# Transformer decoder layer with self-attention, cross-attention, MLP and non-local term

A Trainium2 kernel in raw Bass, and a series of changes to it. Each change is traced through the code, then its result is given.

The kernel runs in phases, each with its own buffers, semaphores and one program per engine: a non-local phase that leaves `m2t` and `cb` in DRAM, attention phases, and an MLP phase that adds the non-local product to its result. Sixteen batches are handled one by one in the non-local phase and two per block elsewhere, with the first and last blocks peeled off a `Fori` loop. Each fp32 operand of `product` is split into a rounded high part and a low remainder, and `product` accumulates three matmuls in PSUM. Within a phase, order between engines and transfers comes from counted semaphore waits, and each `Room` clears its semaphores when its phase is left.

## The inputs

The reference program's inputs, by name, type and shape:

~~~text
x: float32 [16, 256, 512]
ctx_2048: float32 [16, 256, 512]
mask_1x1xSxS2_fc1: float32 [1, 1, 256, 256]
mask_Bx1xSxS2_ff1: float32 [16, 1, 256, 256]
L0_xattn_ln1_s: float32 [512]
L0_xattn_ln1_b: float32 [512]
L0_xattn_w_qkv: float32 [512, 1536]
L0_xattn_b_qkv: float32 [1536]
L0_xattn_w_ao: float32 [512, 512]
L0_xattn_b_ao: float32 [512]
L0_xattn_ln2_s: float32 [512]
L0_xattn_ln2_b: float32 [512]
L0_xattn_w_q: float32 [512, 512]
L0_xattn_b_q: float32 [512]
L0_xattn_w_kv: float32 [512, 1024]
L0_xattn_b_kv: float32 [1024]
L0_xattn_w_co: float32 [512, 512]
L0_xattn_b_co: float32 [512]
L0_xattn_ln3_s: float32 [512]
L0_xattn_ln3_b: float32 [512]
L0_xattn_w1: float32 [512, 2048]
L0_xattn_b1: float32 [2048]
L0_xattn_w2: float32 [2048, 512]
L0_xattn_b2: float32 [512]
L1_xattn_theta_w: float32 [128, 256]
L1_xattn_theta_b: float32 [128]
L1_xattn_phi_w: float32 [128, 256]
L1_xattn_phi_b: float32 [128]
L1_xattn_g_w: float32 [128, 256]
L1_xattn_g_b: float32 [128]
L1_xattn_w_w: float32 [256, 128]
L1_xattn_w_b: float32 [256]
L1_xattn_bn_gamma: float32 [256]
L1_xattn_bn_beta: float32 [256]
L1_xattn_bn_mean: float32 [256]
L1_xattn_bn_var: float32 [256]
~~~

## The kernel

This version passes the check below. Parts that the changes do not touch are left out, as marked.

~~~python
from contextlib import ExitStack
import numpy as np
import concourse.bass as bass
import concourse.mybir as mybir
F32 = mybir.dt.float32
F32R = mybir.dt.float32r
ALU = mybir.AluOpType
ACT = mybir.ActivationFunctionType
P = 128
B, S, H = 16, 256, 512
NH, HD = 16, 32
KT = H // P
TPB = S // P
BPB = 2
TOK = BPB * S
TT = TOK // P
NB = B // BPB
HPG = P // HD
NG = BPB * KT
FF = 4 * H
FT = FF // P
CI = 128
EPS = 1e-5
BIG = 3.0e38
DMA = 16
# ... lines 26 to 32 left out
def f32(ap):
    return ap.bitcast(F32)
def column(ap):
    return ap.rearrange("(t p) -> p t", p=P)
def across(ap):
    n = ap.shape[0]
    return ap.rearrange("(a n) -> a n", a=1).broadcast_to([P, n])
def product(pe, out, stationary, moving, first, last):
    (sh, sl), (mh, ml) = stationary, moving
    pe.matmul(out, sh, mh, start=first, stop=False)
    pe.matmul(out, sh, ml, start=False, stop=False)
    return pe.matmul(out, sl, mh, start=False, stop=last)
# ... lines 45 to 57 left out
class Room:
    def __init__(self, nc, stack, tag):
        self.nc, self.stack, self.tag, self.all_sems = nc, stack, tag, []
    def sb(self, name, shape, dtype=F32):
        return self.stack.enter_context(self.nc.sbuf_tensor(f"{self.tag}_{name}", shape, dtype))
    def ps(self, name, shape):
        return self.stack.enter_context(self.nc.psum_tensor(f"{self.tag}_{name}", shape, F32))
    def sem(self, name):
        self.all_sems.append(self.stack.enter_context(self.nc.semaphore(f"{self.tag}_{name}")))
        return self.all_sems[-1]
    def sems(self, name, n):
        return [self.sem(f"{name}{k}") for k in range(n)]
    def block(self):
        self.stack.callback(self.clear)
        return self.stack.enter_context(self.nc.Block())
    def clear(self):
        nums = sorted(sem.num for sem in self.all_sems)
        starts = [n for n in nums if n - 1 not in nums]
        stops = [n + 1 for n in nums if n + 1 not in nums]
        for start, stop in zip(starts, stops):
            self.nc.gpsimd.sem_clear(range(start, stop))
def make_identity(pool, ident, made):
    pool.memset(ident[:, :], 0.0).then_inc(made, 1)
    pool.wait_ge(made, 1)
    pool.affine_select(out=ident[:, :], in_=ident[:, :], compare_op=ALU.not_equal, fill=1.0, base=0,
                       pattern=[[-1, P]], channel_multiplier=1).then_inc(made, 1)
def nonlocal_phase(nc, a, m2t_dram, cb_dram):
    OC = S // P
    with ExitStack() as stack:
        r = Room(nc, stack, "N")
        ident = r.sb("ident", [P, P])
# ... lines 89 to 106 left out
        ctx_h = r.sb("ctx_h", [P, 2, OC, H], F32R)
        ctx_l = r.sb("ctx_l", [P, 2, OC, H], F32R)
        pg = r.sb("pg", [P, 2, KT, 2 * CI])
        pgt = r.sb("pgt", [P, 2, CI])
        m1t = r.sb("m1t", [P, 2, S])
        m2t = r.sb("m2t", [P, 2, OC * S])
        cb = r.sb("cb", [P, 2, OC])
        big = r.ps("big", [P, 4, 512])
        small = r.ps("small", [P, 4, 512])
        ld_c, made = r.sem("ld_c"), r.sem("made")
        po, fixed = r.sem("po"), r.sem("fixed")
        pe_prep = r.sem("pe_prep")
        wh_done, wl_done, ws_done, wt_done = (r.sem(n) for n in ("wh_done", "wl_done", "ws_done", "wt_done"))
        ld = r.sems("ld", 2)
        split_h, split_l = r.sem("split_h"), r.sem("split_l")
        mm_pg, mm_1, mm_2, mm_3, mm_b = (r.sem(n) for n in ("mm_pg", "mm_1", "mm_2", "mm_3", "mm_b"))
        ev_pg, ev_1, ev_2, ev_3, ev_b = (r.sem(n) for n in ("ev_pg", "ev_1", "ev_2", "ev_3", "ev_b"))
        st = r.sems("st", 2)
        block = r.block()
        ctx_d = a["ctx"].rearrange("b (t p) n -> b p t n", p=P)
        CONSTS = 12
        def steps(eng, step):
            step(1, 1)
            step(2, 0)
            with eng.Fori(1, B // 2 - 1) as i:
                step(i * 2 + 1, 1)
                step(i * 2 + 2, 0)
            step(B - 1, 1)
        @block.sync
        def _(sp):
            def small_load(dst, src):
                sp.dma_start(dst, src, allow_slow_non_contiguous=True).then_inc(ld_c, DMA)
            small_load(raw_pg[:, 0, :], a["phi_w"])
            small_load(raw_pg[:, 1, :], a["g_w"])
            for b in range(2):
                sp.dma_start(ctx[:, b, :, :], ctx_d[b]).then_inc(ld[b], DMA)
            small_load(theta[:, :], a["theta_w"])
            small_load(raw_w[:, :, :], a["w_w"].rearrange("(t p) c -> p t c", p=P))
            for k, n in enumerate(("bn_gamma", "bn_beta", "bn_mean", "bn_var", "w_b")):
                small_load(bn[:, k, :], column(a[n]))
            small_load(pg_bias[:, 0:CI], across(a["phi_b"]))
            small_load(pg_bias[:, CI:], across(a["g_b"]))
            sp.dma_start(theta_b[:, :], column(a["theta_b"]), allow_slow_non_contiguous=True).then_inc(ld_c, DMA)
            def load(b, par):
                wait(sp, split_l, b - 1)
                sp.dma_start(ctx[:, par, :, :], ctx_d[b]).then_inc(ld[par], DMA)
            def store(b, par):
                sp.wait_ge(ev_3, b + 1)
                sp.dma_start(m2t_dram[b], m2t[:, par, :]).then_inc(st[par], DMA)
                sp.wait_ge(ev_b, b + 1)
                sp.dma_start(cb_dram[b], cb[:, par, :]).then_inc(st[par], DMA)
            load(2, 0)
            with sp.Fori(1, B // 2 - 1) as i:
                load(i * 2 + 1, 1)
                store(i * 2 - 2, 0)
                load(i * 2 + 2, 0)
                store(i * 2 - 1, 1)
            load(B - 1, 1)
            for n in range(4):
                store(B - 4 + n, n % 2)
            for par in range(2):
                sp.wait_ge(st[par], 2 * DMA * (B // 2))
        @block.gpsimd
        def _(pool):
            make_identity(pool, ident, made)
            pool.memset(half[:, :], -0.5).then_inc(po, 1)
            pool.wait_ge(ld_c, CONSTS * DMA)
            pool.wait_ge(po, 1)
            pool.tensor_scalar(ve[:, :], bn[:, 3, :], EPS, None, ALU.add).then_inc(po, 1)
            pool.wait_ge(po, 2)
            pool.tensor_tensor(inv[:, :], ve[:, :], half[:, :], ALU.pow).then_inc(po, 1)
        @block.tensor
        def _(pe):
            pe.wait_ge(made, 2)
            pe.wait_ge(ld_c, CONSTS * DMA)
            for w in range(2):
                for t in range(OC):
                    last = pe.transpose(big[:, t, w * CI:(w + 1) * CI], raw_pg[:, w, t * P:(t + 1) * P], ident[:, :])
            last.then_inc(pe_prep, 1)
            pe.wait_ge(ws_done, OC)
            for t in range(OC):
                last = pe.transpose(small[:, 0, t * P:(t + 1) * P], w_s[:, t, :], ident[:, :])
            last.then_inc(pe_prep, 1)
            pe.wait_ge(wl_done, 1)
            pe.wait_ge(wt_done, 1)
            def phi_g(b, par, m):
                if m == 0:
                    pe.wait_ge(split_l, b + 1)
                    wait(pe, ev_pg, 2 * b - 2)
                out = big[:, 2 * par + m // 2, (m % 2) * S:(m % 2 + 1) * S]
                for t in range(OC):
# ... lines 198 to 223 left out
            def step(b, par):
                phi_g(b, par, 0)
                phi_g(b, par, 1)
                chain_1(b - 1, 1 - par)
                phi_g(b, par, 2)
                chain_2(b - 1, 1 - par)
                phi_g(b, par, 3)
                chain_3(b - 1, 1 - par)
# ... lines 232 to 238 left out
        def _(act):
            act.wait_ge(pe_prep, 1)
            act.activation(pg_h[:, :, :], big[:, 0:OC, 0:2 * CI], ACT.Copy).then_inc(wh_done, 1)
            def hi(b, par):
                act.wait_ge(ld[par], (b - par) * (DMA // 2) + DMA)
                wait(act, mm_pg, 2 * b - 2)
                act.activation(ctx_h[:, par, :, :], ctx[:, par, :, :], ACT.Copy).then_inc(split_h, 1)
            def out(b, par):
                act.wait_ge(mm_1, b + 1)
                act.activation(pgt[:, par, :], small[:, 0, 0:CI], ACT.Copy).then_inc(ev_1, 1)
                act.wait_ge(mm_2, b + 1)
                act.activation(m1t[:, par, :], small[:, 1, 0:S], ACT.Copy).then_inc(ev_2, 1)
                act.wait_ge(mm_3, b + 1)
                wait(act, st[par], (b - par) * DMA)
                act.activation(m2t[:, par, :], small[:, 2, :], ACT.Copy).then_inc(ev_3, 1)
            def step(b, par):
                if not (isinstance(b, int) and b == B - 1):
                    hi(b + 1, 1 - par)
                out(b - 1, 1 - par)
            hi(0, 0)
            hi(1, 1)
            steps(act, step)
            out(B - 1, 1)
# ... lines 262 to 286 left out
            def add_bias(b, par):
                for n in range(2):
                    dve.wait_ge(mm_pg, 2 * b + (n + 1))
                    wait(dve, mm_1, b - 1)
                    dve.tensor_tensor(pg[:, par, 2 * n:2 * n + 2, :],
                                      big[:, 2 * par + n, :].rearrange("p (m c) -> p m c", m=2),
                                      pg_bias[:, :].unsqueeze(1).to_broadcast([P, 2, 2 * CI]), ALU.add).then_inc(ev_pg, 1)
# ... lines 294 to 297 left out
            def step(b, par):
                if not (isinstance(b, int) and b == B - 1):
                    lo(b + 1, 1 - par)
                add_bias(b, par)
                bias(b - 1, 1 - par)
# ... lines 303 to 307 left out
def attention_phase(nc, tag, rows, context, mask, weights, biases, out_bias, ln_s, ln_b, out):
    cross = context is not None
    with ExitStack() as stack:
# ... lines 311 to 413 left out
        PER_BLOCK = NG + sum(len(a_) + len(b_) for a_, b_ in (in_slot(g, False, False) for g in range(NG)))
        X, E, Q, K_ = ([(c, n, 1) for n in range(4)] for c in "xeqk")
        if cross:
            BEFORE = [*E[:2], "split 1", "statistics", *E[2:], "normalise", "bias 1", *K_[:2], *X, "split 0", "fold 0",
                      "bias 0", "bias 2", Q[0], "scores", "split 2", Q[1], K_[2], "split 3", "maxima", K_[3]]
        else:
            BEFORE = ["statistics", "split 0", "normalise", *X, "fold 0", "bias 0", "split 1", Q[0], "fold 1", "bias 1",
                      "fold 2", "bias 2", K_[0], "scores", "split 2", K_[1], Q[1], "split 3", "maxima"]
        AFTER = [("o", 2, -1), ("o", 3, -1)]
# ... lines 423 to 429 left out
        def phase(eng, before, slot, after):
            units = Units()
            for step in BEFORE:
                if isinstance(step, tuple):
                    before["unit"]((step, units.take()))
                else:
                    name, *part = step.split()
                    if name in before:
                        before[name](*map(int, part))
            def body(blk, first, last):
                for g in range(NG):
                    pre, post = in_slot(g, first, last)
                    pre = [(u, units.take()) for u in pre]
                    pv = None if first and g == 0 else units.take()
                    slot(blk, g, first, last, pre, pv, [(u, units.take()) for u in post])
            body(0, True, False)
            with eng.Fori(1, NB - 1) as i:
                units.enter(i - 1, PER_BLOCK)
                body(i, False, False)
            units.leave(NB - 2)
            body(NB - 1, False, True)
            after(units.take(), [(u, units.take()) for u in AFTER])
        @block.sync
        def _(sp):
            def const(dst, src, sem=ld_c):
                sp.dma_start(dst, src, allow_slow_non_contiguous=True).then_inc(sem, DMA)
            def load_weights(c):
                raw, loaded, _ = raw_of(c)
                for t in range(KT):
                    if place[c] == 3:
                        sp.wait_ge(w_lo, t + 1)
                        if fold[order[0]]:
                            sp.wait_ge(folded, 1)
                    sp.dma_start(raw[:, t, :], weights[c][t * P:(t + 1) * P, :]).then_inc(loaded[t], DMA)
            def load_rows(blk, first):
                for t in range(TT):
                    if not first:
                        sp.wait_ge(x_lo, (blk - 1) * TT + (t + 1))
                    sp.dma_start(x[:, t, :], xd[blk * TT + t]).then_inc(ld_x[t], DMA)
            def load_context(blk, t):
                wait(sp, e_lo, blk * TT + (t - 1))
                sp.dma_start(e[:, t % 2, :], ed[blk * TT + t]).then_inc(ld_e[t % 2], DMA)
            def load_mask(blk, b):
                sp.wait_ge(biased, ((blk - 1) * NG + (b + 1) * KT) * HPG * TPB)
                sp.dma_start(mk[:, b, :, :], md[blk * BPB + b]).then_inc(ld_m[b], DMA)
            def load_res(blk, t):
                wait(sp, st_y[t % 2], (blk * 2 + t // 2) * DMA)
                sp.dma_start(res[:, t % 2, :], xd[blk * TT + t]).then_inc(ld_r[t % 2], DMA)
            def store(blk, t):
                sp.wait_ge(y_ok, blk * TT + (t + 1))
                sp.dma_start(yd[blk * TT + t], res[:, t % 2, :]).then_inc(st_y[t % 2], DMA)
            if cross:
# ... lines 482 to 497 left out
            for b in range(n_mask):
                sp.dma_start(mk[:, b, :, :], md[b]).then_inc(ld_m[b], DMA)
            load_weights(order[3])
            load_res(0, 0)
            load_res(0, 1)
            def body(blk, first, last):
                if not last:
                    load_rows(blk + 1, False)
                    if cross:
                        load_context(blk + 1, 0)
                        load_context(blk + 1, 1)
                if cross and not first:
                    load_mask(blk, 1)
                if not first:
                    store(blk - 1, 0)
                    load_res(blk - 1, 2)
                if cross and not last:
                    load_context(blk + 1, 2)
                if not first:
                    store(blk - 1, 1)
                    load_res(blk - 1, 3)
                if cross and not last:
                    load_context(blk + 1, 3)
                if not first:
                    store(blk - 1, 2)
                    load_res(blk, 0)
                    store(blk - 1, 3)
                    load_res(blk, 1)
                if cross and not last:
                    load_mask(blk + 1, 0)
            body(0, True, False)
            with sp.Fori(1, NB - 1) as i:
                body(i, False, False)
            body(NB - 1, False, True)
            store(NB - 1, 0)
            load_res(NB - 1, 2)
            store(NB - 1, 1)
            load_res(NB - 1, 3)
            store(NB - 1, 2)
            store(NB - 1, 3)
            for n in range(2):
                sp.wait_ge(st_y[n], DMA * (B * TPB // 2))
        @block.gpsimd
        def _(pool):
            def deviations(blk):
                pool.wait_ge(ln_mv, blk + 1)
                pool.tensor_tensor(ve[:, :], mv[:, :, 1], eps[:, :], ALU.add).then_inc(ln_ve, 1)
                pool.wait_ge(ln_ve, blk + 1)
                pool.tensor_tensor(rstd[:, :], ve[:, :], half[:, :], ALU.pow).then_inc(ln_rs, 1)
            def add_bias(blk, t):
                pool.wait_ge(ld_r[t % 2], (blk * 2 + (t // 2 + 1)) * DMA)
                pool.tensor_tensor(res[:, t % 2, :], res[:, t % 2, :], o_bias[:, :], ALU.add).then_inc(res_ok, 1)
            def addend(blk, b):
                n = blk * n_mask + (b + 1)
                whole = lambda c: big_one[:, c:c + 1].unsqueeze(2).to_broadcast([P, TPB, S])
                pool.wait_ge(ld_m[b], (blk + 1) * DMA)
                pool.tensor_tensor(ma[:, b, :, :], mk[:, b, :, :], whole(0), ALU.subtract).then_inc(m1_ok, 1)
                pool.wait_ge(m1_ok, n)
                pool.tensor_tensor(ma[:, b, :, :], ma[:, b, :, :], whole(1), ALU.mult).then_inc(m_ok, 1)
            make_identity(pool, ident, made)
            for tile, value in ((half[:, :], -0.5), (eps[:, :], EPS), (big_one[:, 0:1], 1.0), (big_one[:, 1:2], 10000.0)):
                pool.memset(tile, value).then_inc(half_ok, 1)
            pool.wait_ge(half_ok, 4)
            deviations(0)
            for b in range(n_mask):
                addend(0, b)
            pool.wait_ge(ld_c, n_consts * DMA)
            add_bias(0, 0)
            add_bias(0, 1)
            def body(blk, first, last):
                if cross and not first:
                    addend(blk, 1)
                if not last:
                    deviations(blk + 1)
                if not first:
                    add_bias(blk - 1, 2)
                    add_bias(blk - 1, 3)
                    add_bias(blk, 0)
                    add_bias(blk, 1)
                if cross and not last:
                    addend(blk + 1, 0)
            body(0, True, False)
            with pool.Fori(1, NB - 1) as i:
                body(i, False, False)
            body(NB - 1, False, True)
            add_bias(NB - 1, 2)
            add_bias(NB - 1, 3)
        @block.tensor
        def _(pe):
# ... lines 587 to 603 left out
            def steps_of(item, blk, first):
# ... lines 605 to 608 left out
                def transposes():
                    occupy(unit, bank, blk)
                    if kind == "x":
                        pe.wait_ge(ln_x, tb * TT + (n + 1))
                    else:
                        pe.wait_ge(ld_e[n % 2], (tb * 2 + (n // 2 + 1)) * DMA)
# ... lines 615 to 623 left out
                sh, sl = {"q": (xt_h, xt_l), "k": (et_h, et_l), "v": (et_h, et_l), "o": (ct_h, ct_l)}[kind]
                def step(t):
                    if t == 0:
                        occupy(unit, bank, blk)
                        if first:
                            pe.wait_ge(w_lo, (place[part] + 1) * KT)
                        if kind == "q":
                            pe.wait_ge(x_lo, (tb + 1) * TT)
                        elif kind == "k":
                            pe.wait_ge(src_lo, (tb + 1) * TT)
                        elif kind == "v":
                            pe.wait_ge(src_lo, tb * TT + (n + 1))
                        else:
                            pe.wait_ge(c_lo, tb * NG + (n // TPB + 1) * KT)
                    w = (w_h[:, t, wcols], w_l[:, t, wcols])
                    if kind in "qk":
                        last = product(pe, o, w, (sh[:, t, :], sl[:, t, :]), t == 0, t == KT - 1)
                    else:
                        last = product(pe, o, (sh[:, t, cols], sl[:, t, cols]), w, t == 0, t == KT - 1)
                    if t == KT - 1:
                        last.then_inc(done, 1)
# ... lines 645 to 690 left out
            def older():
                for b in range(2):
                    kind, n, rel = in_bank[b]
                    in_bank[b] = kind, n, rel - 1
# ... lines 695 to 713 left out
            def after(pv, items):
                older()
                for j in range(HPG):
                    turn(NB - 1, NG - 1, j)
                weigh(NB - 1, NG - 1, pv[0], NB, -1)
                run(items, NB, False)
# ... lines 720 to 722 left out
            def split_weights(c):
                raw, loaded, count = raw_of(c)
                if c == order[0]:
                    act.wait_ge(lns_ok, 1)
                for t in range(KT):
                    act.wait_ge(loaded[t], count)
                    act.activation(w_h[:, t, c * H:(c + 1) * H], raw[:, t, :], ACT.Copy,
                                   scale=factor(c, t)).then_inc(w_hi, 1)
# ... lines 731 to 787 left out
            def after(pv, items):
                for j in range(HPG):
                    turned_out(NB - 1, NG - 1, j)
                weighed(NB - 1, NG - 1, pv)
            phase(act, before, slot, after)
        @block.vector
        def _(dve):
            def split_weights(c):
                raw = raw_of(c)[0]
                if c == order[0]:
                    dve.wait_ge(ld_ln, 2 * DMA)
                    dve.tensor_scalar(lns_q[:, :], lns[:, :], scale, None, ALU.mult).then_inc(lns_ok, 1)
                    dve.wait_ge(lns_ok, 1)
                for t in range(KT):
                    dve.wait_ge(w_hi, place[c] * KT + t + 1)
                    hi, lo = f32(w_h[:, t, c * H:(c + 1) * H]), w_l[:, t, c * H:(c + 1) * H]
                    if c < 3 and fold[c]:
                        dve.scalar_tensor_tensor(lo, raw[:, t, :], factor(c, t), hi, ALU.mult, ALU.subtract)\
                           .then_inc(w_lo, 1)
                    else:
                        dve.tensor_tensor(lo, raw[:, t, :], hi, ALU.subtract).then_inc(w_lo, 1)
# ... lines 809 to 894 left out
            def normalise(blk, t):
                if t == 0:
                    dve.wait_ge(ln_rs, blk + 1)
                dve.tensor_scalar(x[:, t, :], x[:, t, :], mv[:, t, 0:1], rstd[:, t:t + 1],
                                  ALU.subtract, ALU.mult).then_inc(ln_x, 1)
# ... lines 900 to 909 left out
            def slot(blk, g, first, last, pre, pv, post):
# ... lines 911 to 934 left out
                if g == 0 and not last:
                    aggregate(blk + 1)
            def after(pv, items):
                weighed(NB - 1, NG - 1, pv)
                for item in items:
                    read(item, NB)
            phase(dve, before, slot, after)
def mlp_phase(nc, rows, w1, b1, w2, b2, ln_s, ln_b, m2t_dram, cb_dram, out):
    with ExitStack() as stack:
# ... lines 944 to 971 left out
        cb = r.sb("cb", [P, BPB, TPB])
        y = r.sb("y", [P, 2, H])
        acc = r.ps("acc", [P, TT, 512])
        hb = r.ps("hb", [P, 2, 512])
        banks = r.ps("banks", [P, 2, 512])
        made, half_ok = r.sem("made"), r.sem("half_ok")
        ld_c, ld_ln = r.sem("ld_c"), r.sem("ld_ln")
        ld_w, ld_x, ld_t, ld_m = r.sems("ld_w", 4), r.sems("ld_x", TT), r.sems("ld_t", TT), r.sem("ld_m")
        ld_b = r.sems("ld_b", BPB)
        ld_m_end = r.sem("ld_m_end")
        st_y = r.sems("st_y", 2)
        w_hi, w_lo, w_lo0 = r.sem("w_hi"), r.sem("w_lo"), r.sem("w_lo0")
        ln_st, ln_mv, ln_ve, ln_rs = (r.sem(f"ln_{n}") for n in ("st", "mv", "ve", "rs"))
        ln_n, ln_g, ln_x = (r.sem(f"ln_{n}") for n in ("n", "g", "x"))
        x_g = r.sem("x_g")
        done, x_hi, x_lo = r.sem("done"), r.sem("x_hi"), r.sem("x_lo")
        h_done, h_act, h_hi, h_lo = (r.sem(n) for n in ("h_done", "h_act", "h_hi", "h_lo"))
        a_done, t_bias, t_ok = r.sem("a_done"), r.sem("t_bias"), r.sem("t_ok")
        t_hi, t_lo, m2_hi, m2_lo, y_ok = (r.sem(n) for n in ("t_hi", "t_lo", "m2_hi", "m2_lo", "y_ok"))
        block = r.block()
        xd = rows.rearrange("b (t p) n -> (b t) p n", p=P)
        yd = out.rearrange("b (t p) n -> (b t) p n", p=P)
        n_consts = 2
        first_chunks = [(1, t, 0) for t in range(KT)]
        slot_chunks = [[(2, f, 0)] + ([(1, f % KT, f // KT + 1)] if f // KT + 1 < KT else []) for f in range(FT)]
        chunks = first_chunks + [c for s in slot_chunks for c in s]
        number = {c: n for n, c in enumerate(chunks)}
        def split(n):
            return (w_lo0, n + 1) if n < len(first_chunks) else (w_lo, n + 1 - len(first_chunks))
        def operands(b, end=False):
            whole = t_sb[:, b * TPB:(b + 1) * TPB, :]
            if end and b == BPB - 1:
                return whole, x[:, 0, :], xt_h[:, 0:TPB, :], xt_l[:, 0:TPB, :], xt_h[:, TPB, :], xt_l[:, TPB, :]
            return whole, m2[:, :], t_h[:, :, :], t_l[:, :, :], m2_h[:, :], m2_l[:, :]
        def parts_of(c):
            m, t, quarter = c
            cols = slice(quarter * 512, (quarter + 1) * 512)
            return (w1_h[:, t, cols], w1_l[:, t, cols]) if m == 1 else (w2_h[:, t, :], w2_l[:, t, :])
        AT = {3: (0, 0), 4: (0, 1), 9: (1, 0), 10: (1, 1)}
        TURNS = [("x", t, 1) for t in range(TT)]
        def read_out(unit, blk):
            kind, n, rel = unit
            if kind == "x":
                return x_lo, (blk + rel) * TT + (n + 1)
            return y_ok, (blk + rel + 1) * TT + (n[0] * TPB + n[1] + 1)
        def phase(eng, before, slot, after):
            units = Units()
            before([(u, units.take()) for u in TURNS])
            def body(blk, first, last):
                for f in range(FT):
                    unit = (("p", AT[f], -1), units.take()) if f in AT and not first else None
                    turns = [(u, units.take()) for u in TURNS] if f == FT - 1 and not last else []
                    slot(blk, f, first, last, unit, turns)
            body(0, True, False)
            with eng.Fori(1, NB - 1) as i:
                units.enter(i - 1, len(AT) + TT)
                body(i, False, False)
            units.leave(NB - 2)
            body(NB - 1, False, True)
            after([(("p", AT[f], -1), units.take()) for f in sorted(AT)])
        @block.sync
        def _(sp):
            def load_chunk(n):
# ... lines 1035 to 1037 left out
                src = w1[t * P:(t + 1) * P, quarter * 512:(quarter + 1) * 512] if m == 1 else w2[t * P:(t + 1) * P, :]
                sp.dma_start(t_sb[:, n % 4, :], src).then_inc(ld_w[n % 4], DMA)
            def load_rows(blk, first):
                for t in range(TT):
                    if not first:
                        sp.wait_ge(x_lo, (blk - 1) * TT + (t + 1))
                    sp.dma_start(x[:, t, :], xd[blk * TT + t]).then_inc(ld_x[t], DMA)
            def load_t(blk, t):
                sp.dma_start(t_sb[:, t, :], xd[blk * TT + t]).then_inc(ld_t[t], DMA)
            def load_m2(blk, b):
                if isinstance(blk, int) and blk * BPB + b == B - 1:
                    sp.wait_ge(x_lo, NB * TT)
                    sp.dma_start(operands(b, True)[1], m2t_dram[B - 1]).then_inc(ld_m_end, DMA)
                else:
                    sp.wait_ge(m2_lo, blk * BPB + (b + 1))
                    sp.dma_start(m2[:, :], m2t_dram[blk * BPB + b]).then_inc(ld_m, DMA)
                sp.wait_ge(y_ok, blk * TT + (b + 1) * TPB)
                sp.dma_start(cb[:, b, :], cb_dram[blk * BPB + b]).then_inc(ld_b[b], DMA)
            def store(blk, b, t):
                sp.wait_ge(y_ok, (blk + 1) * TT + (b * TPB + t + 1))
                sp.dma_start(yd[blk * TT + (b * TPB + t)], y[:, t, :]).then_inc(st_y[t], DMA)
            for n in range(2):
                sp.sem_inc(st_y[n], DMA)
            load_rows(0, True)
            for dst, src in ((ln_scale, across(ln_s)), (ln_shift, across(ln_b))):
# ... lines 1063 to 1065 left out
            for dst, src in ((b1_col, column(b1)), (b2_row, across(b2))):
                sp.dma_start(dst[:, :], src, allow_slow_non_contiguous=True).then_inc(ld_c, DMA)
            load_rows(1, False)
            for n in range(4, len(chunks)):
# ... lines 1070 to 1073 left out
            def body(blk, last):
                if not last:
                    load_rows(blk + 1, False)
                load_m2(blk - 1, 0)
                load_m2(blk - 1, 1)
                for b in range(BPB):
                    for t in range(TPB):
                        store(blk - 1, b, t)
                    for t in range(TPB):
                        load_t(blk, b * TPB + t)
# ... lines 1084 to 1094 left out
        def _(pool):
            def deviations(blk):
                pool.wait_ge(ln_mv, blk + 1)
                pool.tensor_tensor(ve[:, :], mv[:, :, 1], eps[:, :], ALU.add).then_inc(ln_ve, 1)
                pool.wait_ge(ln_ve, blk + 1)
                pool.tensor_tensor(rstd[:, :], ve[:, :], half[:, :], ALU.pow).then_inc(ln_rs, 1)
            def normalise(blk):
                deviations(blk)
                wait_apart(pool, ln_rs, blk + 1)
                for t in range(TT):
                    pool.tensor_scalar(x[:, t, :], x[:, t, :], mv[:, t, 0:1], rstd[:, t:t + 1],
                                       ALU.subtract, ALU.mult).then_inc(ln_n, 1)
                    pool.wait_ge(ln_n, (blk - 1) * TT + (t + 1))
                    pool.tensor_tensor(x[:, t, :], x[:, t, :], ln_scale[:, :], ALU.mult).then_inc(ln_g, 1)
                    pool.wait_ge(ln_g, (blk - 1) * TT + (t + 1))
                    pool.tensor_tensor(x[:, t, :], x[:, t, :], ln_shift[:, :], ALU.add).then_inc(ln_x, 1)
            def add_bias(blk):
                for t in range(TT):
                    pool.wait_ge(ld_t[t], (blk + 1) * DMA)
                    pool.tensor_tensor(t_sb[:, t, :], t_sb[:, t, :], b2_row[:, :], ALU.add).then_inc(t_bias, 1)
            make_identity(pool, ident, made)
            pool.memset(half[:, :], -0.5).then_inc(half_ok, 1)
            pool.memset(eps[:, :], EPS).then_inc(half_ok, 1)
            pool.wait_ge(half_ok, 2)
            deviations(0)
            for n in range(len(first_chunks)):
                hi, lo = parts_of(chunks[n])
                pool.wait_ge(w_hi, n + 1)
                pool.tensor_tensor(lo, t_sb[:, n, :], f32(hi), ALU.subtract).then_inc(w_lo0, 1)
            pool.wait_ge(ld_ln, 2 * DMA)
            pool.wait_ge(ld_c, n_consts * DMA)
            normalise(1)
            add_bias(0)
            with pool.Fori(1, NB - 1) as i:
                normalise(i + 1)
                add_bias(i)
            add_bias(NB - 1)
        @block.tensor
        def _(pe):
# ... lines 1134 to 1138 left out
            def older():
                for b in range(2):
                    if in_bank[b] is not None:
                        kind, n, rel = in_bank[b]
                        in_bank[b] = kind, n, rel - 1
            def turn(item, blk):
                unit, (bank, _) = item
                occupy(unit, bank, blk)
                n, tb = unit[1], blk + unit[2]
                pe.wait_ge(ln_x, tb * TT + (n + 1))
                for f in range(KT):
                    last = pe.transpose(banks[:, bank, f * P:(f + 1) * P], x[:, n, f * P:(f + 1) * P], ident[:, :])
                last.then_inc(done, 1)
            def hidden(blk, f, first):
                n = blk * FT + f
                if f == 0:
                    pe.wait_ge(x_lo, (blk + 1) * TT)
                if first and f % KT == 0:
                    pe.wait_ge(*split(number[(1, KT - 1, f // KT)]))
# ... lines 1158 to 1165 left out
                    pe.wait_ge(*split(number[(2, f, 0)]))
                if f == 0:
                    wait(pe, t_ok, blk * TT)
                pe.wait_ge(h_lo, blk * FT + (f + 1))
                for t in range(TT):
                    rows_ = slice(t * P, (t + 1) * P)
                    last = product(pe, acc[:, t, :], (h_h[:, f % 2, rows_], h_l[:, f % 2, rows_]),
                                   (w2_h[:, f, :], w2_l[:, f, :]), f == 0, f == FT - 1)
                last.then_inc(a_done, 1)
            def last_product(item, blk, end=False):
                unit, (bank, _) = item
                b, o = unit[1]
                tb = blk + unit[2]
                occupy(unit, bank, blk)
                pe.wait_ge(t_lo, tb * BPB + (b + 1))
                pe.wait_ge(m2_lo, tb * BPB + (b + 2))
                _, _, th, tl, mh, ml = operands(b, end)
                for t in range(TPB):
                    cols = slice(t * S + o * P, t * S + (o + 1) * P)
                    last = product(pe, banks[:, bank, :], (mh[:, cols], ml[:, cols]), (th[:, t, :], tl[:, t, :]),
                                   t == 0, t == TPB - 1)
                last.then_inc(done, 1)
            def before(items):
                pe.wait_ge(made, 2)
                for item in items:
                    turn(item, -1)
                older()
            def slot(blk, f, first, last, unit, turns):
                if f == 0 and not first:
# ... lines 1195 to 1200 left out
                if unit:
                    last_product(unit, blk)
                if f == FT - 1:
                    for item in turns[2:]:
                        turn(item, blk)
                    second(blk, f, first)
            def after(items):
                older()
                for item in items:
                    last_product(item, NB, True)
            phase(pe, before, slot, after)
        @block.scalar
        def _(act):
            def split_weights(c):
                n = number[c]
                act.wait_ge(ld_w[n % 4], (n // 4 + 1) * DMA)
                act.activation(parts_of(c)[0], t_sb[:, n % 4, :], ACT.Copy).then_inc(w_hi, 1)
            def turned(item, blk):
                (kind, n, rel), (bank, count) = item
                act.wait_ge(done, count)
                act.activation(xt_h[:, :, n * P:(n + 1) * P], banks[:, bank, :].rearrange("p (f c) -> p f c", f=KT),
                               ACT.Copy).then_inc(x_hi, 1)
            def split_t(blk, b, end=False):
                whole, raw, th, _, mh, _ = operands(b, end)
                own = end and b == BPB - 1
                act.wait_ge(t_ok, blk * TT + (b + 1) * TPB)
                if not own:
                    act.wait_ge(y_ok, (blk + 1) * TT + b * TPB)
                act.activation(th, whole, ACT.Copy).then_inc(t_hi, 1)
                act.wait_ge(*((ld_m_end, DMA) if own else (ld_m, (blk * BPB + (b + 1)) * DMA)))
                act.activation(mh, raw, ACT.Copy).then_inc(m2_hi, 1)
            def before(items):
                for c in first_chunks:
                    split_weights(c)
                for item in items:
                    turned(item, -1)
                act.wait_ge(ld_c, n_consts * DMA)
            def slot(blk, f, first, last, unit, turns):
                if first:
                    for c in slot_chunks[f]:
                        split_weights(c)
                n = blk * FT + f
                act.wait_ge(h_done, n + 1)
                wait(act, h_lo, n - 1)
                act.activation(hf[:, f % 2, :], hb[:, f % 2, :], ACT.Gelu_apprx_tanh, bias=b1_col[:, f:f + 1])\
                   .then_inc(h_act, 1)
                if not first and f in (0, 5):
                    split_t(blk - 1, f // 5)
                for item in turns:
                    turned(item, blk)
            def after(items):
                split_t(NB - 1, 0, True)
                split_t(NB - 1, 1, True)
            phase(act, before, slot, after)
        @block.vector
        def _(dve):
            def split_weights(c):
                n = number[c]
                hi, lo = parts_of(c)
                dve.wait_ge(w_hi, n + 1)
                dve.tensor_tensor(lo, t_sb[:, n % 4, :], f32(hi), ALU.subtract).then_inc(w_lo, 1)
            def statistics(blk):
                for t in range(TT):
# ... lines 1264 to 1267 left out
                for t in range(TT):
                    last = dve.bn_aggr(mv[:, t, :], stats[:, t, :])
                last.then_inc(ln_mv, 1)
            def turned(item, blk):
                (kind, n, rel), (bank, count) = item
                rows_ = slice(n * P, (n + 1) * P)
                dve.wait_ge(x_hi, (blk + rel) * TT + (n + 1))
                dve.tensor_tensor(xt_l[:, :, rows_], banks[:, bank, :].rearrange("p (f c) -> p f c", f=KT),
                                  f32(xt_h[:, :, rows_]), ALU.subtract).then_inc(x_lo, 1)
            def split_t(blk, b, end=False):
                whole, raw, th, tl, mh, ml = operands(b, end)
                n = blk * BPB + (b + 1)
                dve.wait_ge(t_hi, n)
                dve.tensor_tensor(tl, whole, f32(th), ALU.subtract).then_inc(t_lo, 1)
                dve.wait_ge(m2_hi, n)
                dve.tensor_tensor(ml, raw, f32(mh), ALU.subtract).then_inc(m2_lo, 1)
            def last_out(item, blk):
                (kind, (b, o), rel), (bank, count) = item
                tb = blk + rel
                dve.wait_ge(done, count)
                dve.wait_ge(ld_b[b], (tb + 1) * DMA)
                dve.wait_ge(st_y[o], (tb * BPB + (b + 1)) * DMA)
                dve.scalar_tensor_tensor(y[:, o, :], banks[:, bank, :], cb[:, b, o:o + 1], t_sb[:, b * TPB + o, :],
                                         ALU.add, ALU.add).then_inc(y_ok, 1)
            def before(items):
                dve.sem_inc(y_ok, TT)
                dve.sem_inc(m2_lo, 1)
                statistics(0)
                dve.wait_ge(ld_ln, 2 * DMA)
                dve.wait_ge(ln_rs, 1)
                for t in range(TT):
                    dve.scalar_tensor_tensor(x[:, t, :], x[:, t, :], mv[:, t, 0:1], ln_scale[:, :],
                                             ALU.subtract, ALU.mult).then_inc(x_g, 1)
                for t in range(TT):
                    dve.wait_ge(x_g, t + 1)
                    dve.scalar_tensor_tensor(x[:, t, :], x[:, t, :], rstd[:, t:t + 1], ln_shift[:, :],
                                             ALU.mult, ALU.add).then_inc(ln_x, 1)
                for item in items:
                    turned(item, -1)
                statistics(1)
            def slot(blk, f, first, last, unit, turns):
# ... lines 1309 to 1324 left out
                    last_out(unit, blk)
                for item in turns:
                    turned(item, blk)
                if f == FT - 1:
                    dve.wait_ge(a_done, n + 1)
                    for t in range(TT):
                        dve.wait_ge(t_bias, blk * TT + (t + 1))
                        dve.tensor_tensor(t_sb[:, t, :], acc[:, t, :], t_sb[:, t, :], ALU.add).then_inc(t_ok, 1)
            def after(items):
                split_t(NB - 1, 0, True)
                split_t(NB - 1, 1, True)
                for item in items:
                    last_out(item, NB)
            phase(dve, before, slot, after)
def decoder_layer_and_nonlocal(nc, a, out):
    m2t = nc.dram_tensor("m2t", [B, P, TPB * S], F32, kind="Internal").ap()
    cb = nc.dram_tensor("cb", [B, P, TPB], F32, kind="Internal").ap()
    x1 = nc.dram_tensor("x1", [B, S, H], F32, kind="Internal").ap()
    x2 = nc.dram_tensor("x2", [B, S, H], F32, kind="Internal").ap()
    nl = {k[len("L1_xattn_"):]: v for k, v in a.items() if k.startswith("L1_xattn_")}
    d = {k[len("L0_xattn_"):]: v for k, v in a.items() if k.startswith("L0_xattn_")}
# ... lines 1346 to 1354 left out
def kernel(**inputs):
# ... lines 1356 to 1359 left out
    for name, value in inputs.items():
        arrays[name] = np.ascontiguousarray(value)
        aps[name] = nc.dram_tensor(name, arrays[name].shape, mybir.dt.from_np(arrays[name].dtype),
                                   kind="ExternalInput").ap()
    out = nc.dram_tensor("out", [B, S, H], F32, kind="ExternalOutput").ap()
# ... lines 1365 to 1367 left out
~~~

## The check

Each version is built for the chip and then run in the instruction-level simulator with its race detector on. The run must end, and the outputs must be finite and agree with the reference within bounds. A version can fail by a data race (a PSUM bank conflict among them), a semaphore race, a deadlock, NaN or inf, wrong values, a read of memory that it has not written, or a refusal by the build. The simulator fills memory that was never written with NaN and refuses most reads of bytes that still belong to an earlier tile.

## Change 1, to the kernel above

This one passes the check and is taken as given; a later change starts from it.

~~~diff
--- before.py
+++ after.py
@@ -998,11 +998,6 @@
         number = {c: n for n, c in enumerate(chunks)}
         def split(n):
             return (w_lo0, n + 1) if n < len(first_chunks) else (w_lo, n + 1 - len(first_chunks))
-        def operands(b, end=False):
-            whole = t_sb[:, b * TPB:(b + 1) * TPB, :]
-            if end and b == BPB - 1:
-                return whole, x[:, 0, :], xt_h[:, 0:TPB, :], xt_l[:, 0:TPB, :], xt_h[:, TPB, :], xt_l[:, TPB, :]
-            return whole, m2[:, :], t_h[:, :, :], t_l[:, :, :], m2_h[:, :], m2_l[:, :]
         def parts_of(c):
             m, t, quarter = c
             cols = slice(quarter * 512, (quarter + 1) * 512)
@@ -1045,12 +1040,8 @@
             def load_t(blk, t):
                 sp.dma_start(t_sb[:, t, :], xd[blk * TT + t]).then_inc(ld_t[t], DMA)
             def load_m2(blk, b):
-                if isinstance(blk, int) and blk * BPB + b == B - 1:
-                    sp.wait_ge(x_lo, NB * TT)
-                    sp.dma_start(operands(b, True)[1], m2t_dram[B - 1]).then_inc(ld_m_end, DMA)
-                else:
-                    sp.wait_ge(m2_lo, blk * BPB + (b + 1))
-                    sp.dma_start(m2[:, :], m2t_dram[blk * BPB + b]).then_inc(ld_m, DMA)
+                sp.wait_ge(m2_lo, blk * BPB + (b + 1))
+                sp.dma_start(m2[:, :], m2t_dram[blk * BPB + b]).then_inc(ld_m, DMA)
                 sp.wait_ge(y_ok, blk * TT + (b + 1) * TPB)
                 sp.dma_start(cb[:, b, :], cb_dram[blk * BPB + b]).then_inc(ld_b[b], DMA)
             def store(blk, b, t):
@@ -1172,17 +1163,16 @@
                     last = product(pe, acc[:, t, :], (h_h[:, f % 2, rows_], h_l[:, f % 2, rows_]),
                                    (w2_h[:, f, :], w2_l[:, f, :]), f == 0, f == FT - 1)
                 last.then_inc(a_done, 1)
-            def last_product(item, blk, end=False):
+            def last_product(item, blk):
                 unit, (bank, _) = item
                 b, o = unit[1]
                 tb = blk + unit[2]
                 occupy(unit, bank, blk)
                 pe.wait_ge(t_lo, tb * BPB + (b + 1))
                 pe.wait_ge(m2_lo, tb * BPB + (b + 2))
-                _, _, th, tl, mh, ml = operands(b, end)
                 for t in range(TPB):
                     cols = slice(t * S + o * P, t * S + (o + 1) * P)
-                    last = product(pe, banks[:, bank, :], (mh[:, cols], ml[:, cols]), (th[:, t, :], tl[:, t, :]),
+                    last = product(pe, banks[:, bank, :], (m2_h[:, cols], m2_l[:, cols]), (t_h[:, t, :], t_l[:, t, :]),
                                    t == 0, t == TPB - 1)
                 last.then_inc(done, 1)
             def before(items):
@@ -1207,8 +1197,10 @@
             def after(items):
                 older()
                 for item in items:
-                    last_product(item, NB, True)
+                    last_product(item, NB)
             phase(pe, before, slot, after)
+        def split_of_t(blk, b):
+            return t_sb[:, b * TPB:(b + 1) * TPB, :], t_h[:, :, :], t_l[:, :, :], blk * BPB + (b + 1)
         @block.scalar
         def _(act):
             def split_weights(c):
@@ -1220,15 +1212,13 @@
                 act.wait_ge(done, count)
                 act.activation(xt_h[:, :, n * P:(n + 1) * P], banks[:, bank, :].rearrange("p (f c) -> p f c", f=KT),
                                ACT.Copy).then_inc(x_hi, 1)
-            def split_t(blk, b, end=False):
-                whole, raw, th, _, mh, _ = operands(b, end)
-                own = end and b == BPB - 1
+            def split_t(blk, b):
+                whole, hi, _, n = split_of_t(blk, b)
                 act.wait_ge(t_ok, blk * TT + (b + 1) * TPB)
-                if not own:
-                    act.wait_ge(y_ok, (blk + 1) * TT + b * TPB)
-                act.activation(th, whole, ACT.Copy).then_inc(t_hi, 1)
-                act.wait_ge(*((ld_m_end, DMA) if own else (ld_m, (blk * BPB + (b + 1)) * DMA)))
-                act.activation(mh, raw, ACT.Copy).then_inc(m2_hi, 1)
+                act.wait_ge(y_ok, (blk + 1) * TT + b * TPB)
+                act.activation(hi, whole, ACT.Copy).then_inc(t_hi, 1)
+                act.wait_ge(ld_m, n * DMA)
+                act.activation(m2_h[:, :], m2[:, :], ACT.Copy).then_inc(m2_hi, 1)
             def before(items):
                 for c in first_chunks:
                     split_weights(c)
@@ -1249,8 +1239,8 @@
                 for item in turns:
                     turned(item, blk)
             def after(items):
-                split_t(NB - 1, 0, True)
-                split_t(NB - 1, 1, True)
+                split_t(NB - 1, 0)
+                split_t(NB - 1, 1)
             phase(act, before, slot, after)
         @block.vector
         def _(dve):
@@ -1274,13 +1264,12 @@
                 dve.wait_ge(x_hi, (blk + rel) * TT + (n + 1))
                 dve.tensor_tensor(xt_l[:, :, rows_], banks[:, bank, :].rearrange("p (f c) -> p f c", f=KT),
                                   f32(xt_h[:, :, rows_]), ALU.subtract).then_inc(x_lo, 1)
-            def split_t(blk, b, end=False):
-                whole, raw, th, tl, mh, ml = operands(b, end)
-                n = blk * BPB + (b + 1)
+            def split_t(blk, b):
+                whole, hi, lo, n = split_of_t(blk, b)
                 dve.wait_ge(t_hi, n)
-                dve.tensor_tensor(tl, whole, f32(th), ALU.subtract).then_inc(t_lo, 1)
+                dve.tensor_tensor(lo, whole, f32(hi), ALU.subtract).then_inc(t_lo, 1)
                 dve.wait_ge(m2_hi, n)
-                dve.tensor_tensor(ml, raw, f32(mh), ALU.subtract).then_inc(m2_lo, 1)
+                dve.tensor_tensor(m2_l[:, :], m2[:, :], f32(m2_h[:, :]), ALU.subtract).then_inc(m2_lo, 1)
             def last_out(item, blk):
                 (kind, (b, o), rel), (bank, count) = item
                 tb = blk + rel
@@ -1331,9 +1320,11 @@
                         dve.wait_ge(t_bias, blk * TT + (t + 1))
                         dve.tensor_tensor(t_sb[:, t, :], acc[:, t, :], t_sb[:, t, :], ALU.add).then_inc(t_ok, 1)
             def after(items):
-                split_t(NB - 1, 0, True)
-                split_t(NB - 1, 1, True)
-                for item in items:
+                split_t(NB - 1, 0)
+                for item in items[:2]:
+                    last_out(item, NB)
+                split_t(NB - 1, 1)
+                for item in items[2:]:
                     last_out(item, NB)
             phase(dve, before, slot, after)
 def decoder_layer_and_nonlocal(nc, a, out):
~~~

## Change 2, on top of change 1

This one passes the check and is taken as given; later changes start from it.

~~~diff
--- before.py
+++ after.py
@@ -978,7 +978,6 @@
         ld_c, ld_ln = r.sem("ld_c"), r.sem("ld_ln")
         ld_w, ld_x, ld_t, ld_m = r.sems("ld_w", 4), r.sems("ld_x", TT), r.sems("ld_t", TT), r.sem("ld_m")
         ld_b = r.sems("ld_b", BPB)
-        ld_m_end = r.sem("ld_m_end")
         st_y = r.sems("st_y", 2)
         w_hi, w_lo, w_lo0 = r.sem("w_hi"), r.sem("w_lo"), r.sem("w_lo0")
         ln_st, ln_mv, ln_ve, ln_rs = (r.sem(f"ln_{n}") for n in ("st", "mv", "ve", "rs"))
~~~

## Change 3, on top of change 2

~~~diff
--- before.py
+++ after.py
@@ -516,15 +516,20 @@
                 if not first:
                     store(blk - 1, 1)
                     load_res(blk - 1, 3)
+                    store(blk - 1, 2)
+                    load_res(blk, 0)
                 if cross and not last:
+                    load_context(blk + 1, 2)
                     load_context(blk + 1, 3)
                 if not first:
-                    store(blk - 1, 2)
-                    load_res(blk, 0)
                     store(blk - 1, 3)
                     load_res(blk, 1)
                 if cross and not last:
-                    load_mask(blk + 1, 0)
+                    for b in range(BPB):
+                        sp.wait_ge(biased, (blk * NG + (b + 1) * KT) * HPG * TPB)
+                        sp.dma_start(mk[:, b, :, :], md[(blk + 1) * BPB + b]).then_inc(ld_m[b], DMA)
+                store(blk, 0)
+                load_res(blk, 2)
             body(0, True, False)
             with sp.Fori(1, NB - 1) as i:
                 body(i, False, False)
~~~

The change reorders the attention phase's sync `body`, loads both masks of the next block in a loop there, and ends each block with `store(blk, 0)` and `load_res(blk, 2)`. Two things are to be checked: whether `ld_m[1]`, `ld_r[0]` and `st_y[0]` rise per block by the amounts their waiters count on, and whether the `biased` and `y_ok` waits at the block's end can be met there.

`add_bias` and `load_res` count two loads and two stores of `res[:, 0, :]` per block. The new `body` keeps `store(blk - 1, 0)` and `load_res(blk - 1, 2)` near its top and adds that pair for `blk` at its end, so `ld_r[0]` and `st_y[0]` rise by 48 against 32. Under `cross`, `ld_m[1]` rises by 32 against 16.

At the block's end the mask loop asks `biased` ≥ 64·blk + 32·(b + 1), the value in `load_mask(blk + 1, b)`. `store(0, 0)` asks `y_ok` ≥ 1, and its tile's `load_res(0, 0)` is queued before `body`.

The counts break first. `body(0, True, False)` ends with `load_res(0, 2)`, which rewrites `res[:, 0, :]` and takes `ld_r[0]` from 16 to 32. Block 1 then repeats `store(0, 0)`. Its `y_ok` ≥ 1 was met long before and covers only the load at 16. Both transfers are on the sync queue, but the Trainium skill, "DMA: Bandwidth & Descriptors", says a queue does not make a later read see an earlier write. The read of `res` races that load. The doubled masks are a second fault, absent where there is no context.

Verdict: it fails with a data race.

Result: the version failed with a data race.

~~~text
RaceCondition: Single-core race (core 0)
READ(S_res) without proper synchronization with prior op WRITE(S_res) that updates S_ld_r0 to 32, but this READ only waited on S_ld_r0 >= 16. Both are SDMA packets (numbered per (queue, engine) ring, over the whole run, in the order their producers registered them): prior is packets on HWDGE queue of SP (qSPDynamicHW) engines 0,1,2,3,4,5,6,7,8,9,10,11,12,13,14,15 (#94 on engine 0); current is packets on HWDGE queue of SP (qSPDynamicHW) engines 0,1,2,3,4,5,6,7,8,9,10,11,12,13,14,15 (#99 on engine 0): same ring (engine 0), but no packet from #94 up to (not including) #99 carries DMB, and a bit o [cut]
[cut]
~~~

## Change 4, on top of change 2

~~~diff
--- before.py
+++ after.py
@@ -76,6 +76,7 @@
         stops = [n + 1 for n in nums if n + 1 not in nums]
         for start, stop in zip(starts, stops):
             self.nc.gpsimd.sem_clear(range(start, stop))
+        self.nc.all_engine_barrier()
 def make_identity(pool, ident, made):
     pool.memset(ident[:, :], 0.0).then_inc(made, 1)
     pool.wait_ge(made, 1)
@@ -113,24 +114,22 @@
         cb = r.sb("cb", [P, 2, OC])
         big = r.ps("big", [P, 4, 512])
         small = r.ps("small", [P, 4, 512])
-        ld_c, made = r.sem("ld_c"), r.sem("made")
-        po, fixed = r.sem("po"), r.sem("fixed")
-        pe_prep = r.sem("pe_prep")
-        wh_done, wl_done, ws_done, wt_done = (r.sem(n) for n in ("wh_done", "wl_done", "ws_done", "wt_done"))
+        ld_c, made, pe_prep, po, fixed = (r.sem(n) for n in ("ld_c", "made", "pe_prep", "po", "fixed"))
+        ws_done, wh_done, wl_done, wt_done = (r.sem(n) for n in ("ws_done", "wh_done", "wl_done", "wt_done"))
         ld = r.sems("ld", 2)
         split_h, split_l = r.sem("split_h"), r.sem("split_l")
+        ev_pg, ev_1, ev_2, ev_3, ev_b = (r.sem(n) for n in ("ev_pg", "ev_1", "ev_2", "ev_3", "ev_b"))
         mm_pg, mm_1, mm_2, mm_3, mm_b = (r.sem(n) for n in ("mm_pg", "mm_1", "mm_2", "mm_3", "mm_b"))
-        ev_pg, ev_1, ev_2, ev_3, ev_b = (r.sem(n) for n in ("ev_pg", "ev_1", "ev_2", "ev_3", "ev_b"))
         st = r.sems("st", 2)
         block = r.block()
         ctx_d = a["ctx"].rearrange("b (t p) n -> b p t n", p=P)
         CONSTS = 12
         def steps(eng, step):
             step(1, 1)
-            step(2, 0)
             with eng.Fori(1, B // 2 - 1) as i:
+                step(i * 2, 0)
                 step(i * 2 + 1, 1)
-                step(i * 2 + 2, 0)
+            step(B - 2, 0)
             step(B - 1, 1)
         @block.sync
         def _(sp):
~~~

The change adds an all-engine barrier after the semaphore clear, reorders semaphore allocations in `nonlocal_phase`, and regroups the calls in `steps` around the loop. Two things are to be checked: whether `steps` runs each batch from 1 to `B - 1` once, in order and with its own parity, and whether every engine reaches the barrier with no semaphore of the phase still in use at the clear.

`B // 2 - 1` is 7, so `i` runs from 1 to 6. `step(1, 1)` stands before the loop, the loop's two calls cover batches 2 to 13, and `step(B - 2, 0)` and `step(B - 1, 1)` add 14 and 15. Even batches carry parity 0 and odd ones 1. At `b` = 2, `hi(3, 1)` waits for `ld[1]` ≥ 2·8 + 16 = 32, the loads of batches 1 and 3, and `out(1, 1)` asks `st[1]` ≥ 0, which any count meets. At 14, `hi(15, 1)` still runs; at 15 the test against `B - 1` stops it. The regrouped allocations bind every name to the semaphore of that name.

`block` registers `self.clear` before entering `nc.Block()`, so the block closes first and the clear follows, an order unchanged from the version before, which passed. The sync engine ends by waiting for 2·16·8 = 256 on each `st`, which is every store. The cleared ranges hold only numbers from `all_sems`. `self.nc.all_engine_barrier()` is called outside every engine's function and under no condition, so all five streams hold it once per phase, and in the pool's stream it comes after the clear. No engine raises a later phase's semaphore ahead of that clear.

Verdict: it passes the check.

Result: the version passed the check.

## Change 5, on top of change 2

~~~diff
--- before.py
+++ after.py
@@ -529,8 +529,6 @@
             with sp.Fori(1, NB - 1) as i:
                 body(i, False, False)
             body(NB - 1, False, True)
-            store(NB - 1, 0)
-            load_res(NB - 1, 2)
             store(NB - 1, 1)
             load_res(NB - 1, 3)
             store(NB - 1, 2)
@@ -539,6 +537,12 @@
                 sp.wait_ge(st_y[n], DMA * (B * TPB // 2))
         @block.gpsimd
         def _(pool):
+            def normalise(blk):
+                deviations(blk)
+                wait_apart(pool, ln_rs, blk + 1)
+                for t in range(TT):
+                    pool.tensor_scalar(x[:, t, :], x[:, t, :], mv[:, t, 0:1], rstd[:, t:t + 1],
+                                       ALU.subtract, ALU.mult).then_inc(ln_x, 1)
             def deviations(blk):
                 pool.wait_ge(ln_mv, blk + 1)
                 pool.tensor_tensor(ve[:, :], mv[:, :, 1], eps[:, :], ALU.add).then_inc(ln_ve, 1)
@@ -565,12 +569,9 @@
             add_bias(0, 0)
             add_bias(0, 1)
             def body(blk, first, last):
-                if cross and not first:
-                    addend(blk, 1)
                 if not last:
-                    deviations(blk + 1)
+                    normalise(blk + 1)
                 if not first:
-                    add_bias(blk - 1, 2)
                     add_bias(blk - 1, 3)
                     add_bias(blk, 0)
                     add_bias(blk, 1)
~~~

The change drops `store(NB - 1, 0)` and `load_res(NB - 1, 2)` from the sync tail, and in the pool's `body` replaces `deviations` by a new `normalise` and omits `addend(blk, 1)` and `add_bias(blk - 1, 2)`. Two things are to be checked: whether each tile of `x` is normalised once, with `ln_x` counted accordingly, and whether every `res` tile and mask gets the transfers and additions its waiters expect.

In the version it starts from, the vector engine's `normalise(blk, t)` waits for `ln_rs` ≥ `blk + 1`, rewrites `x[:, t, :]` in place and raises `ln_x`. It supplies the four counts per block behind `pe.wait_ge(ln_x, tb * TT + (n + 1))`, and the diff leaves it there. The pool's `body(0, True, False)` now opens with `normalise(1)`. There `deviations(1)` raises `ln_rs` to 2, and four `tensor_scalar` instructions read and rewrite the same tiles of `x`.

Both engines are released by `ln_rs` ≥ 2 alone, and neither waits for the other's `ln_x`. Nothing orders the pool's read of `x[:, 0, :]` against the vector engine's write of it, which is a data race. In either order the tile is normalised twice, and `ln_x` rises by 8 per block from block 1 on.

The second place is broken too. Without `store(NB - 1, 0)`, `st_y[0]` stops at 240 against the final 256; without `load_res(NB - 1, 2)`, `ld_r[0]` stops at 240 against the 256 of `add_bias(NB - 1, 2)`. The omitted `add_bias(blk - 1, 2)` and `addend(blk, 1)` are missed from block 1 on. All of these come after block 0, where the race already stands.

Verdict: it fails with a data race.

Result: the version failed with a data race.

~~~text
RaceCondition: Single-core race (core 0)
READ(S_x) without proper synchronization with prior op WRITE(S_x) which is DVE instruction #161, but this READ is only synchronized with DVE instructions through #160.
Prior Instruction I-4810 : DVE TensorScalarPtr wait:S[S_ln_rs]>=2 out=[dt.float32@S_x_set:[[2048, 128], [1, 512]]] in=[dt.float32@S_x_set:[[2048, 128], [1, 512]], dt.float32@S_mv_set:[[8, 128], [1, 1]], dt.float32@S_rstd_set:[[4, 128], [1, 1]]] op0=AluOpType.subtract reverse0=False op1=AluOpType.mult reverse1=False apply_transpose=False is_tensor_scalar_addr=False is_scalar_tensor_tensor=False is_tensor_tensor_scan=False negate_second_output=False  update:S[S_ln_x]++1
[cut]
~~~
